# Transformer layer: self- and cross-attention, feed-forward block and routed experts

A Trainium2 kernel in raw Bass, and a series of changes to it. Each change is traced through the code, then its result is given.

The kernel runs phases over 2048 tokens: setup, normalisation, projections, three attentions, a feed-forward block and an expert mixture. A projection phase computes fp32 queries and, for self-attention, keys, splits them into three bf16 parts on the vector engine and the Pool, and stores the parts to DRAM. An attention phase walks batches and eight head pairs by a plan list that every compute engine follows: grains find score maxima, which are split, transposed and written into extra rows of QP, and score tiles then carry the subtraction into the exponential. The sync engine loads KP and QP batch by batch and counts the QP loads, and in self-attention the KP loads too, on qk_in. Rings of PSUM banks and small slots are handed over by counting semaphores, many of which start at a preset count so that the first waits pass.

## The inputs

The reference program's inputs, by name, type and shape:

~~~text
x: float32 [8, 256, 128]
ctx_1024: float32 [8, 1601, 128]
mask_Bx1x1xS2_ff0: float32 [8, 1, 1, 1601]
L0_attn_Wq: float32 [128, 128]
L0_attn_Wk: float32 [128, 128]
L0_attn_Wv: float32 [128, 128]
L0_attn_Wo: float32 [128, 128]
L0_attn_rel_emb: float32 [32, 16]
L0_xattn_cq_w: float32 [128, 128]
L0_xattn_cq_b: float32 [128]
L0_xattn_ck_w: float32 [128, 128]
L0_xattn_ck_b: float32 [128]
L0_xattn_cv_w: float32 [128, 128]
L0_xattn_cv_b: float32 [128]
L0_xattn_co_w: float32 [128, 128]
L0_xattn_co_b: float32 [128]
L0_xattn_co_g: float32 [128]
L0_xattn_co_be: float32 [128]
L0_xattn_sq_w: float32 [128, 128]
L0_xattn_sq_b: float32 [128]
L0_xattn_sk_w: float32 [128, 128]
L0_xattn_sk_b: float32 [128]
L0_xattn_sv_w: float32 [128, 128]
L0_xattn_sv_b: float32 [128]
L0_xattn_so_w: float32 [128, 128]
L0_xattn_so_b: float32 [128]
L0_xattn_so_g: float32 [128]
L0_xattn_so_be: float32 [128]
L0_xattn_fi_w: float32 [128, 512]
L0_xattn_fi_b: float32 [512]
L0_xattn_fo_w: float32 [512, 128]
L0_xattn_fo_b: float32 [128]
L0_xattn_fo_g: float32 [128]
L0_xattn_fo_be: float32 [128]
L0_ffn_w_gate: float32 [128, 8]
L0_ffn_w_gate_up: float32 [8, 128, 1024]
L0_ffn_w_down: float32 [8, 512, 128]
~~~

## The kernel

This version passes the check below. Parts that the changes do not touch are left out, as marked.

~~~python
import numpy as np
import concourse.bass as bass
from concourse import mybir
from contextlib import ExitStack
F32 = mybir.dt.float32
BF16 = mybir.dt.bfloat16
U32 = mybir.dt.uint32
ALU = mybir.AluOpType
ACT = mybir.ActivationFunctionType
AX = mybir.AxisListType
B, S, D = 8, 256, 128
H, HD = 16, 8
NCTX = 1601
TOK = B * S
NT = TOK // 128
QT = S // 128
PAIRS = H // 2
TERMS_Q = (0, 0, 0, 1, 1, 2)
TERMS_K = (0, 1, 2, 0, 1, 0)
TROWS = 2 * HD
ROW_M, ROW_MASK = TROWS * len(TERMS_Q), TROWS * len(TERMS_Q) + 3
K_RUNS = ((0, 3), (3 * TROWS, 2), (5 * TROWS, 1))
ONES = float(np.array([0x3F803F80], np.uint32).view(np.float32)[0])
SCALE = float(HD) ** -0.5
FF = 512
FT = FF // 128
E = 8
EPS = 1e-5
NBUCKET = 32
NREL = 2 * S - 1
BW = S + 128
CTX_TILES = (NCTX + 127) // 128
LAST_BATCH = B - 1
# ... lines 34 to 44 left out
class Build:
# ... lines 46 to 50 left out
    def sb(self, name, shape, dt=F32, stack=None):
        self.names += 1
        return (stack or self.stack).enter_context(self.nc.sbuf_tensor(f"{name}_{self.names}", shape, dt))
    def sem(self, name, stack):
        self.names += 1
        if not self.sems:
            stack.callback(self.clear)
        self.sems.append(self.nc.alloc_semaphore(f"{name}_{self.names}"))
        return self.sems[-1]
# ... lines 60 to 63 left out
def allocate(k):
# ... lines 65 to 83 left out
    k.BANK = [k.stack.enter_context(nc.psum_tensor(f"bank{i}", [128, 512], F32)) for i in range(8)]
    k.RING = [bank[:, :] for bank in k.BANK]
    k.PO, k.PX = k.BANK[6], k.BANK[7]
    def dram(name, shape, dt):
        return nc.dram_tensor(name, shape, dt, kind="Internal")
# ... lines 89 to 94 left out
ROW = {n: i for i, n in enumerate(["cv_b", "co_b", "co_g", "co_be", "sv_b", "so_b", "so_g", "so_be",
                                   "fo_b", "fo_g", "fo_be"])}
COL = {"cq": 0, "ck": 1, "sq": 2, "sk": 3, "fi": 4}
WQ = {"A": 0, "C": 2, "S": 4}
def permuted(ap):
    return ap.rearrange("a (p s d) -> a s d p", p=PAIRS, s=2)
def zeros(k, shape):
    return bass.AP(tensor=k.ins["zeros"].tensor, offset=0, ap=[[0, n] for n in shape] + [[1, TOK // 2]])
def phase_setup(k):
    nc, I = k.nc, k.ins
    with ExitStack() as st:
# ... lines 106 to 135 left out
        def _(sp):
            for dst, src in loads:
                sp.dma_start(dst, src).then_inc(loaded, 16)
            sp.wait_ge(dve, 11)
            sp.dma_start(k.dU.ap().rearrange("a h n -> h a n"), fu[:, :, :]).then_inc(stored, 16)
            sp.dma_start(k.dV.ap(), fv[:, :]).then_inc(stored, 16)
            sp.wait_ge(filled, 3)
            sp.dma_start(k.QP[ROW_M:ROW_M + 3, :, :, :].rearrange("r p s n -> r (p s) n").bitcast(F32),
                         zeros(k, [3, 2 * PAIRS])).then_inc(stored, 16)
            sp.wait_ge(stored, 48)
        @block.gpsimd
        def _(pl):
            nc.gpsimd.memset(k.QP[96:128, :, :, :].bitcast(F32), ONES).then_inc(filled, 1)
            nc.gpsimd.memset(k.KP[96:128, :, :].bitcast(F32), 0.0).then_inc(filled, 1)
            pl.wait_ge(filled, 2)
            nc.gpsimd.memset(k.KP[96:99, :, :].bitcast(F32), ONES).then_inc(filled, 1)
        @block.vector
        def _(v):
            nc.vector.memset(k.HALF[:, :], -0.5)
            nc.vector.memset(k.QP[0:96, :, :, :].bitcast(F32), 0.0)
            v.wait_ge(loaded, n_loads)
            nc.vector.tensor_copy(k.ID[:, :], const[:, 0:128])
            nc.vector.tensor_copy(k.SEL[:, :], const[:, 256:])
            for i in range(4):
                nc.vector.tensor_copy(k.WQK[:, 2 + i, :].rearrange("a (s d p) -> a s d p", s=2, d=HD),
                                      permuted(qk[:, i, :])).then_inc(dve, 1)
            nc.vector.tensor_copy(k.FLIP[:, :], const[:, 128:256])
            nc.vector.tensor_copy(k.IDB[:, :], const[:, 0:128]).then_inc(dve, 1)
            for i in range(4):
# ... lines 165 to 191 left out
        def _(pe):
            pe.wait_ge(loaded, n_loads)
            for i in range(2):
                nc.tensor.matmul(k.RING[i][0:H, 0:NREL], emb[:, :], hot[:, i, :],
                                 start=True, stop=True).then_inc(table, 1)
            for i in range(4):
                last = nc.tensor.transpose(k.RING[2][:, 128 * i:128 * (i + 1)], raw[:, i, :], const[:, 0:128])
            last.then_inc(w_t, 1)
            pe.wait_ge(dve, 6)
            for i in range(8):
                last = nc.tensor.matmul(k.RING[3][:, i:i + 1], prow[0:1, i, :], const[0:1, 0:1],
                                        start=True, stop=True)
            last.then_inc(bias_t, 1)
def phase_norm(k, src, dst, then_transpose=True):
    nc = k.nc
    with ExitStack() as st:
# ... lines 208 to 216 left out
        def _(v):
            for t in range(NT):
                nc.vector.bn_stats(k.STAT[:, t, :], src[:, t, :]).then_inc(stats, 1)
            for t in range(NT):
                v.wait_ge(stats, t + 1)
                nc.vector.bn_aggr(k.MV[:, t, :], k.STAT[:, t, :]).then_inc(meanvar, 1)
            v.wait_ge(meanvar, NT)
            nc.vector.tensor_scalar(k.RSTD[:, :], k.MV[:, :, 1], EPS, None, ALU.add).then_inc(eps_added, 1)
            v.wait_ge(rstd, 1)
            for t in range(NT):
                nc.vector.tensor_scalar(dst[:, t, :], src[:, t, :], k.MV[:, t, 0:1], k.RSTD[:, t:t + 1],
                                        ALU.subtract, ALU.mult).then_inc(normed, 1)
        @block.gpsimd
        def _(pl):
            pl.wait_ge(eps_added, 1)
            nc.gpsimd.tensor_tensor(k.RSTD[:, :], k.RSTD[:, :], k.HALF[:, :], ALU.pow).then_inc(rstd, 1)
        @block.tensor
        def _(pe):
            for g in range(NT // 4):
                pe.wait_ge(normed, 4 * (g + 1))
                for j in range(4):
                    last = nc.tensor.transpose(k.RING[g][:, 128 * j:128 * (j + 1)], dst[:, 4 * g + j, :], k.ID[:, :])
                last.then_inc(turned, 1)
        @block.scalar
        def _(act):
            for g in range(NT // 4):
                act.wait_ge(turned, g + 1)
                nc.scalar.activation(k.XT[:, 512 * g:512 * (g + 1)], k.RING[g], ACT.Copy)
def split_parts(eng, ns, sem, base, parts, x):
    ns.tensor_copy(parts[0], x).then_inc(sem, 1)
    eng.wait_ge(sem, base + 1)
    ns.tensor_tensor(x, x, parts[0], ALU.subtract).then_inc(sem, 1)
    eng.wait_ge(sem, base + 2)
    ns.tensor_copy(parts[1], x).then_inc(sem, 1)
    eng.wait_ge(sem, base + 3)
    ns.tensor_tensor(parts[2], x, parts[1], ALU.subtract).then_inc(sem, 1)
def phase_projections(k, name, bq, bk, bv, keys):
    nc = k.nc
    wq, n = WQ[name], {"A": 0, "C": 1, "S": 2}[name]
    items = [(what, c) for c in range(4) for what in ("qk" if keys else "q")]
    with ExitStack() as st:
        xf = k.sb("xf", [128, 4, 512], stack=st)
        parts = k.sb("parts", [128, 2, 3, TOK], BF16, stack=st)
        mask = k.sb("mask", [B, NCTX], stack=st) if name == "C" else None
        mparts = k.sb("mparts", [B, 3, NCTX], BF16, stack=st) if name == "C" else None
        projected = k.sem("projected", st)
        copied = k.sem("copied", st)
        split = [k.sem("split_even", st), k.sem("split_odd", st)]
        v_ready = k.sem("v_ready", st)
        stored = k.sem("stored", st)
        mask_in = k.sem("mask_in", st)
        mask_split = k.sem("mask_split", st)
        block = st.enter_context(nc.Block())
        @block.tensor
        def _(pe):
            for i, (what, c) in enumerate(items):
                if i >= 4:
                    pe.wait_ge(copied, i - 3)
                nc.tensor.matmul(k.RING[4 + i % 4], k.WQK[:, wq + (what == "k"), :], k.XT[:, 512 * c:512 * (c + 1)],
                                 start=True, stop=True).then_inc(projected, 1)
            for g in range(NT // 4 if keys else 0):
                for j in range(4):
                    t = 4 * g + j
                    last = nc.tensor.matmul(k.RING[g][:, 128 * j:128 * (j + 1)], k.XT[:, 128 * t:128 * (t + 1)],
                                            k.WVO[:, wq, :], start=True, stop=True)
                last.then_inc(v_ready, 1)
        @block.scalar
        def _(act):
            for i, (what, c) in enumerate(items):
                act.wait_ge(projected, i + 1)
                if i >= 4:
                    act.wait_ge(split[i % 2], 4 * (i // 2 - 1))
                bias = (bq if what == "q" else bk)
                nc.scalar.activation(xf[:, i % 4, :], k.RING[4 + i % 4], ACT.Identity,
                                     bias=k.COLS[:, bias:bias + 1] if bias is not None else 0.0,
                                     scale=SCALE if what == "q" else 1.0).then_inc(copied, 1)
        def split_items(eng, ns, odd):
            for i, (what, c) in enumerate(items):
                if i % 2 == odd:
                    eng.wait_ge(copied, i + 1)
                    split_parts(eng, ns, split[odd], 4 * (i // 2),
                                [parts[:, int(what == "k"), a, 512 * c:512 * (c + 1)] for a in range(3)], xf[:, i % 4, :])
        @block.vector
        def _(v):
            split_items(v, nc.vector, 0)
            for g in range(NT // 4 if keys else 0):
                v.wait_ge(v_ready, g + 1)
                src = k.RING[g].rearrange("p (t d) -> p t d", t=4)
                if bv is None:
                    nc.vector.tensor_copy(k.VN[:, 4 * g:4 * g + 4, :], src)
                else:
                    nc.vector.tensor_tensor(k.VN[:, 4 * g:4 * g + 4, :], src,
                                            k.ROWS[:, bv:bv + 1, :].broadcast_to([128, 4, D]), ALU.add)
            if name == "C":
                v.wait_ge(mask_in, 16)
                split_parts(v, nc.vector, mask_split, 0, [mparts[:, a, :] for a in range(3)], mask[:, :])
        @block.gpsimd
        def _(pl):
            split_items(pl, nc.gpsimd, 1)
        @block.sync
        def _(sp):
            if name == "C":
                sp.dma_start(mask[:, :], k.ins["mask"].rearrange("b x y n -> (b x y) n")).then_inc(mask_in, 16)
            made = 0
            if name != "A":
                sp.dma_start(k.QP[ROW_M:ROW_M + 3, :, :, :].rearrange("r p s n -> r (p s) n").bitcast(F32),
                         zeros(k, [3, 2 * PAIRS])).then_inc(stored, 16)
                made += 1
            if name == "S":
                sp.dma_start(k.KP[ROW_MASK:ROW_MASK + 3, :, :].bitcast(F32), zeros(k, [3, PAIRS])).then_inc(stored, 16)
                made += 1
            for i, (what, c) in enumerate(items):
                sp.wait_ge(split[i % 2], 4 * (i // 2 + 1))
                dram = (k.dQ if what == "q" else k.dK)[n].ap().rearrange("a s d p n -> (s d p) a n")
                sp.dma_start(dram[:, :, 512 * c:512 * (c + 1)],
                             parts[:, int(what == "k"), :, 512 * c:512 * (c + 1)]).then_inc(stored, 16)
                made += 1
            if name == "C":
                sp.wait_ge(mask_split, 4)
                sp.dma_start(k.dMask.ap(), mparts[:, :, :]).then_inc(stored, 16)
                made += 1
            sp.wait_ge(stored, 16 * made)
def phase_load_bias(k):
    nc = k.nc
    with ExitStack() as st:
        flipped = [t[:, :, :].bitcast(BF16).rearrange("p t d -> p (t d)")[:, 0:H // 2 * BW] for t in (k.Y, k.CA)]
        loaded, turned, taken = k.sem("loaded", st), k.sem("turned", st), k.sem("taken", st)
# ... lines 344 to 347 left out
        def _(sp):
            for half in range(2):
                src = bass.AP(tensor=k.dV.ap().tensor, offset=half * H // 2 * NREL,
                              ap=[[1, 128], [NREL, H // 2], [1, BW]])
                sp.dma_start(flipped[half].rearrange("p (h c) -> p h c", h=H // 2), src).then_inc(loaded, 16)
            for a in range(3):
                src = bass.AP(tensor=k.dU.ap().tensor, offset=a * H * NREL, ap=[[1, 128], [NREL, H], [1, BW]])
                sp.dma_start(k.U[:, a, :, :], src).then_inc(loaded, 16)
            sp.wait_ge(loaded, 80)
        @block.tensor
        def _(pe):
            pe.wait_ge(loaded, 80)
            for i, (half, a) in enumerate(pieces):
                if i >= 2:
                    pe.wait_ge(taken, i - 1)
                nc.tensor.matmul(k.RING[i % 2], k.FLIP[:, :], flipped[half][:, a:a + 512], start=True, stop=True).then_inc(turned, 1)
        @block.scalar
        def _(act):
            for i, (half, a) in enumerate(pieces):
                act.wait_ge(turned, i + 1)
                o = half * (H // 2 * BW) + a
                nc.scalar.copy(out[:, o:o + 512], k.RING[i % 2]).then_inc(taken, 1)
def ring_slot(i, size, period):
    if i >= size:
        return i % size, size
    return i, i + period - max(n for n in range(period) if n % size == i)
def cross_plan(p):
    T, G, LEAD = CTX_TILES, 4 * QT * 2, 3
    rounds = {1: [("T", i, 0) for i in range(4)], 2: [("K", i, 0) for i in range(4)],
              3: [("V", 0, 0), ("V", 1, 0)], 4: [("V", 2, 0), ("V", 3, 0)]}.get(p, [])
    rounds = [("norm", 0, 0)] + rounds[:2] + [("m", 0, 2)] + rounds[2:]
    plan = []
    for j in range(T):
        t = j + LEAD
        plan.append(("s", t % T, 1 + t // T))
        if j % 2 == 0 and j // 2 < len(rounds):
            plan.append(rounds[j // 2])
        if j % 2 == 1 or j == T - 1:
            plan.append(("v", j // 2, 1))
        plan += [("g", g, 3) for g in range(G * j // T, G * (j + 1) // T)]
    return plan + [("o", 0, 1), ("neg", 0, 3)]
def self_plan(p):
    return [("norm", 0, 0), ("s", 0, 2), ("s", 1, 2), ("v", 0, 1), ("o", 0, 1), ("g", 0, 5), ("m", 0, 3), ("g", 1, 5),
            ("neg", 0, 5)]
def phase_attention(k, name):
    nc = k.nc
    cross, bias = name == "C", name == "A"
    T = CTX_TILES if cross else QT
    N = NCTX if cross else S
    rows = [min(128, N - 128 * t) for t in range(T)]
    CW = (NCTX + 3) // 4
    chunks = [(c * CW, min(CW, N - c * CW)) for c in range(4)]
    grains = ([(s, qt, a, w) for s in range(2) for qt in range(QT) for a, w in chunks]
              if cross else [(s, None, 0, N) for s in range(2)])
    G = len(grains)
    NV = (T + 1) // 2
    NP = 8 if cross else 4
    GRAIN_BANKS, SCORE_BANKS, PM = (k.BANK[0:3], k.BANK[3:6], k.PX) if cross else (k.BANK[0:2], k.BANK[3:6], k.BANK[2])
    NG = len(GRAIN_BANKS)
    EARLY = 3 if cross else 5
    fours = [list(range(t, min(t + 4, T))) for t in range(0, T, 4)]
    LOADS = len(K_RUNS) + 1
    QK_LOADS = 2 * len(TERMS_Q) + (0 if cross else len(K_RUNS))
    EXP0, PV0, READ0, ONE, SPLIT0, MT0 = 8, 8, 8, 1, 16, 4
    with ExitStack() as st:
        VP = k.sb("VP", [128, PAIRS, T, 2, HD + 1], stack=st)
        PT = k.sb("PT", [128, NP, 2 * S], stack=st) if cross else k.XT[:, :].rearrange("p (r n) -> p r n", r=NP)
        OT = k.sb("OT", [128, 2, S], stack=st)
        MG = k.sb("MG", [128, 4, 4, 4], stack=st)
        MN = k.sb("MN", [128, 4, 4], stack=st)
        MP = k.sb("MP", [128, 4, 4, 3], BF16, stack=st)
        REC = k.sb("REC", [128, QT, 2], stack=st)
        TOUCH = k.sb("TOUCH", [1, 8], stack=st)
        ZERO = k.sb("ZERO", [128, 1], stack=st)
        JUNK = k.sb("JUNK", [128, 4, S], BF16, stack=st) if bias else None
        if cross:
            CN = k.sb("CN", [128, T, D], stack=st)
            CT = k.sb("CT", [128, T * 128], stack=st)
            KF = k.sb("KF", [128, 2, CW], stack=st)
            KPARTS = k.sb("KPARTS", [128, 3, N], BF16, stack=st)
        def sem(n):
            return k.sem(n, st)
        m_ready, m_read = sem("m_ready"), sem("m_read")
        neg_ready, max_split, m_turned, m_rows = sem("neg_ready"), sem("max_split"), sem("m_turned"), sem("m_rows")
        s_ready, exp_done, pv_done = sem("s_ready"), sem("exp_done"), sem("pv_done")
        o_read, sums_turned, rec_done, sums_done = sem("o_read"), sem("sums_turned"), sem("rec_done"), sem("sums_done")
        qk_in = sem("qk_in")
        vp_ready, psum_cleared, vp_cleared = sem("vp_ready"), sem("psum_cleared"), sem("vp_cleared")
        vn_cleared = sem("vn_cleared")
        if cross:
            ctx_in, ctx_turned, ctx_t_taken = sem("ctx_in"), sem("ctx_turned"), sem("ctx_t_taken")
            k_made, k_taken, k_split, k_stored = sem("k_made"), sem("k_taken"), sem("k_split"), sem("k_stored")
            v_made, v_taken = sem("v_made"), sem("v_taken")
            kp_in = [sem(f"kp_in{p}") for p in range(PAIRS)]
        block = st.enter_context(nc.Block())
        def units(b, p, per, extra=0):
            return b * (PAIRS * per) + (p * per + extra)
        def shift(b, p, by):
            return (b, p + by) if p + by < PAIRS else (b + 1, p + by - PAIRS)
        def plan(b, p, last):
            items = []
            for what, i, ahead in (cross_plan(p) if cross else self_plan(p)):
# ... lines 450 to 454 left out
            return items
        def all_steps(eng, step):
            for p in range(-EARLY, 0):
                step(0, p, False)
# ... lines 459 to 467 left out
        def _(pe):
            pe.sem_inc(pv_done, PV0)
            pe.sem_inc(m_turned, MT0)
            px_user = {}
            def px_round(user, bank="PX"):
                if bank in px_user:
                    pe.wait_ge(*px_user[bank])
                px_user[bank] = user
            def keys(p, b, a, n):
# ... lines 477 to 479 left out
            def grain(b, p, g):
                s, qt, a, w = grains[g]
                slot, ago = ring_slot(p * G + g, NG, PAIRS * G)
                bank = GRAIN_BANKS[slot]
                pe.wait_ge(m_read, units(b, p, G, g - ago + 1 + READ0))
                if p == 0 and g == 0:
                    pe.wait_ge(qk_in, b * (16 * QK_LOADS) + 16 * QK_LOADS)
                if cross:
                    if g == 0:
# ... lines 489 to 497 left out
            def score_tile(b, p, t):
                if t == 0:
                    pe.wait_ge(m_rows, units(b, p, 1, 1))
                slot, ago = ring_slot(p * T + t, 3, PAIRS * T)
                bank = SCORE_BANKS[slot]
                pe.wait_ge(exp_done, units(b, p, T, t - ago + 1 + EXP0))
                n = rows[t]
                last = nc.tensor.matmul(bank[0:n, :], keys(p, b, 128 * t, n),
# ... lines 506 to 512 left out
            def values(b, p, i):
                tiles = [t for t in (2 * i, 2 * i + 1) if t < T]
                pe.wait_ge(exp_done, units(b, p, T, tiles[-1] + 1 + EXP0))
                if i == 0:
                    pe.wait_ge(o_read, units(b, p, 1, ONE))
                    pe.wait_ge(vp_ready, units(b, p, 1, 1))
                for t in tiles:
                    for s in range(2):
# ... lines 521 to 525 left out
            def max_rows(b, p):
                pe.wait_ge(max_split, units(b, p, 4, 4 + SPLIT0))
                px_round((m_rows, units(b, p, 1, 1)), "PX" if cross else "PM")
                out = PM[:, :].bitcast(BF16)
# ... lines 530 to 532 left out
            def head_sums(b, p):
                pe.wait_ge(o_read, units(b, p, 1, 1 + ONE))
                px_round((sums_done, units(b, p, 1, 1 + ONE)))
                for qt in range(QT):
# ... lines 537 to 539 left out
            def prepare(b, what, i):
# ... lines 541 to 549 left out
                elif what == "K":
# ... lines 551 to 553 left out
                    a, w = chunks[i]
                    nc.tensor.matmul(k.PX[:, 0:w], k.WQK[:, WQ["C"] + 1, :], CT[:, a:a + w],
                                     start=True, stop=True).then_inc(k_made, 1)
                else:
                    px_round((v_taken, done))
                    for j, t in enumerate(fours[i]):
                        m = rows[t]
                        last = nc.tensor.matmul(k.PX[0:m, 128 * j:128 * (j + 1)], CT[:, 128 * t:128 * t + m],
                                                k.WVO[:, WQ["C"], :], start=True, stop=True)
                    last.then_inc(v_made, 1)
            run = {"s": score_tile, "v": values, "g": grain, "m": lambda b, p, i: max_rows(b, p),
                   "norm": lambda b, p, i: head_sums(b, p)}
            def step(b, p, last):
                if p == 0:
                    if cross:
                        px_user["PX"] = (m_rows, units(b, 1, 1, 1))
                    else:
                        px_user["PX"], px_user["PM"] = (sums_done, units(b, 0, 1, ONE)), (m_rows, units(b, 2, 1, 1))
                for what, i, ub, up in plan(b, p, last):
                    if what in run:
                        run[what](ub, up, i)
                    elif what in ("T", "K", "V"):
                        prepare(ub, what, i)
            pe.wait_ge(psum_cleared, 2)
            for what, i in first_rounds:
                prepare(0, what, i)
            all_steps(pe, step)
        @block.scalar
        def _(act):
            act.sem_inc(exp_done, EXP0)
            act.sem_inc(o_read, ONE)
            def exponentials(b, p, t):
                act.wait_ge(s_ready, units(b, p, T, t + 1))
                unit, tile = divmod(p * T + t - NP, T)
                act.wait_ge(pv_done, b * (PAIRS * NV) + (unit * NV + tile // 2 + 1 + PV0))
                n = rows[t]
                nc.scalar.activation(PT[0:n, (p * T + t) % NP, :],
                                     SCORE_BANKS[ring_slot(p * T + t, 3, PAIRS * T)[0]][0:n, :],
                                     ACT.Exp).then_inc(exp_done, 1)
            def place_maxima(b, p):
                act.wait_ge(m_turned, units(b, p, 1, 1 + MT0))
                nc.scalar.copy(k.QP[ROW_M:ROW_M + 3, p, :, bass.ds(b * S, S)],
                               PM[:, :].bitcast(BF16)[ROW_M:ROW_M + 3, 0:2 * S].rearrange("r (s n) -> r s n", s=2)
                               ).then_inc(m_rows, 1)
            def read_sums(b, p):
                act.wait_ge(pv_done, units(b, p, NV, NV + PV0))
                act.wait_ge(sums_turned, units(b, p, 1, 0) + 1)
                nc.scalar.copy(OT[:, p % 2, :], k.PO[:, 0:S]).then_inc(o_read, 1)
            def take(b, what, i):
                if what == "T":
                    act.wait_ge(ctx_turned, b * 4 + (i + 1))
                    w = min(512, N - 512 * i)
                    nc.scalar.copy(CT[:, 512 * i:512 * i + w], k.PX[:, 0:w]).then_inc(ctx_t_taken, 1)
                else:
                    act.wait_ge(k_made, b * 4 + (i + 1))
                    act.wait_ge(k_split, b * 16 + (4 * (i - 1) + SPLIT0))
                    a, w = chunks[i]
                    nc.scalar.activation(KF[:, i % 2, 0:w], k.PX[:, 0:w], ACT.Identity,
                                         bias=k.COLS[:, COL["ck"]:COL["ck"] + 1]).then_inc(k_taken, 1)
            run = {"s": exponentials, "m": lambda b, p, i: place_maxima(b, p), "o": lambda b, p, i: read_sums(b, p)}
            def step(b, p, last):
                for what, i, ub, up in plan(b, p, last):
                    if what in run:
                        run[what](ub, up, i)
                    elif what in ("T", "K"):
                        take(ub, what, i)
            for what, i in first_rounds:
# ... lines 621 to 624 left out
        def _(v):
            v.sem_inc(m_read, READ0)
            v.sem_inc(sums_done, ONE)
            v.sem_inc(sums_turned, 1)
            nc.vector.memset(k.PO[:, :], 0.0).then_inc(psum_cleared, 1)
            nc.vector.memset(k.PX[:, :], 0.0).then_inc(psum_cleared, 1)
            def maxima(b, p, g):
                s, qt, a, w = grains[g]
                bank = GRAIN_BANKS[ring_slot(p * G + g, NG, PAIRS * G)[0]]
                if g == 0:
                    v.wait_ge(max_split, units(b, p, 4, SPLIT0 - 12))
                v.wait_ge(m_ready, units(b, p, G, g + 1))
                if cross:
                    nc.vector.tensor_reduce(MG[:, p % 4, 2 * s + qt, g % 4:g % 4 + 1], bank[:, 0:w],
# ... lines 639 to 651 left out
            def negate(b, p):
                v.wait_ge(m_read, units(b, p, G, G + READ0))
                if cross:
                    nc.vector.tensor_reduce(MN[:, p % 4, :], MG[:, p % 4, :, :], AX.X, ALU.max,
# ... lines 656 to 659 left out
            def divide(b, p):
                v.wait_ge(sums_turned, units(b, p, 1, 1 + 1))
                sums = k.PX[:, 0:32 * QT].rearrange("p (q c) -> p q c", q=QT)[:, :, 0:2 * (HD + 1)]
                sums = sums.rearrange("p q (s c) -> p q s c", s=2)
                nc.vector.reciprocal(REC[:, :, :], sums[:, :, :, HD]).then_inc(rec_done, 1)
                v.wait_ge(rec_done, units(b, p, 1, 1))
                out = k.CA[:, bass.ds(b * QT, QT), 16 * p:16 * (p + 1)].rearrange("p q (s c) -> p q s c", s=2)
                nc.vector.tensor_tensor(out, sums[:, :, :, 0:HD],
                                        REC[:, :, :].unsqueeze(3).broadcast_to([128, QT, 2, HD]),
                                        ALU.mult).then_inc(sums_done, 1)
            def take_values(b, i, first=False):
                v.wait_ge(v_made, b * 4 + (i + 1))
# ... lines 672 to 679 left out
            def step(b, p, last):
                for what, i, ub, up in plan(b, p, last):
                    if what in run:
                        run[what](ub, up, i)
                    elif what == "V":
                        take_values(ub, i)
# ... lines 686 to 693 left out
        def _(pl):
# ... lines 695 to 699 left out
            def copy(out, x):
                zero = ZERO[:, :]
                while len(zero.shape) < len(x.shape):
                    zero = zero.unsqueeze(1)
                return nc.gpsimd.tensor_tensor(out, x, zero.broadcast_to(list(x.shape)), ALU.add)
            def split_maxima(b, p):
                pl.wait_ge(neg_ready, units(b, p, 1, 1))
                pl.wait_ge(m_turned, units(b, p, 1, MT0 - 3))
                x, parts = MN[:, p % 4, :], [MP[:, p % 4, :, a] for a in range(3)]
                copy(parts[0], x).then_inc(max_split, 1)
                pl.wait_ge(max_split, units(b, p, 4, 1 + SPLIT0))
                nc.gpsimd.tensor_tensor(x, x, parts[0], ALU.subtract).then_inc(max_split, 1)
                pl.wait_ge(max_split, units(b, p, 4, 2 + SPLIT0))
                copy(parts[1], x).then_inc(max_split, 1)
                pl.wait_ge(max_split, units(b, p, 4, 3 + SPLIT0))
                nc.gpsimd.tensor_tensor(parts[2], x, parts[1], ALU.subtract).then_inc(max_split, 1)
            def split_keys(b, i):
                pl.wait_ge(k_taken, b * 4 + (i + 1))
                a, w = chunks[i]
                x, parts, done = KF[:, i % 2, 0:w], [KPARTS[:, j, a:a + w] for j in range(3)], SPLIT0 - 4 + 4 * i
                copy(parts[0], x).then_inc(k_split, 1)
                pl.wait_ge(k_split, b * 16 + (done + 1))
                nc.gpsimd.tensor_tensor(x, x, parts[0], ALU.subtract).then_inc(k_split, 1)
                pl.wait_ge(k_split, b * 16 + (done + 2))
                copy(parts[1], x).then_inc(k_split, 1)
                pl.wait_ge(k_split, b * 16 + (done + 3))
                nc.gpsimd.tensor_tensor(parts[2], x, parts[1], ALU.subtract).then_inc(k_split, 1)
            def place_values(b, p):
                if cross:
                    copy(VP[:, p, :, :, 0:HD], k.VN[:, 0:T, 16 * p:16 * (p + 1)].rearrange("p t (s c) -> p t s c", s=2)
                         ).then_inc(vp_ready, 1)
# ... lines 731 to 733 left out
            def step(b, p, last):
                if p == PAIRS - 2 and not last:
                    if cross:
                        pl.wait_ge(v_taken, b * 4 + 8)
                    pl.wait_ge(pv_done, units(b, PAIRS - 2, NV, NV + PV0))
                    for slot in range(PAIRS - 1):
                        place_values(b + 1, slot)
                if p == PAIRS - 1 and not last:
                    pl.wait_ge(pv_done, units(b, PAIRS - 1, NV, NV + PV0))
                    place_values(b + 1, PAIRS - 1)
                for what, i, ub, up in plan(b, p, last):
                    if what == "K":
                        if i == 0:
                            pl.wait_ge(k_stored, b * 48 + 48)
                        split_keys(ub, i)
                    elif what == "neg":
                        split_maxima(ub, up)
# ... lines 751 to 760 left out
        def _(sp):
            which = {"A": 0, "C": 1, "S": 2}[name]
            dQ, dK = (d[which].ap().rearrange("a s d p n -> (a s d) p n") for d in (k.dQ, k.dK))
            def load_batch(b):
                tokens = bass.ds(b * S, S)
                if not cross:
                    for r, parts in K_RUNS:
                        sp.dma_start(k.KP[r:r + TROWS * parts, :, tokens],
                                     dK[0:TROWS * parts, :, tokens]).then_inc(qk_in, 16)
                for t, part in enumerate(TERMS_Q):
                    for s in range(2):
                        r, src = TROWS * t + HD * s, TROWS * part + HD * s
                        sp.dma_start(k.QP[r:r + HD, :, s, tokens], dQ[src:src + HD, :, tokens]).then_inc(qk_in, 16)
            if not cross:
                load_batch(0)
                with sp.Fori(0, B - 1) as b:
                    sp.wait_ge(qk_in, b * (16 * QK_LOADS) + 16 * QK_LOADS)
                    load_batch(b + 1)
                return
            ctx = k.ins["ctx"].rearrange("b n d -> (b n) d")
            dC = k.dC.ap().rearrange("b a s d p n -> (b a s d) p n")
            dM = k.dMask.ap().rearrange("b a n -> (b a) n")
            full = NCTX // 128
            per_batch = 3 * TROWS
            def load_context(b):
                sp.dma_start(CN[:, 0:full, :], ctx[bass.ds(b * NCTX, full * 128), :]
                             .rearrange("(t p) d -> p t d", p=128)).then_inc(ctx_in, 16)
                sp.dma_start(CN[0:rows[full], full, :],
                             ctx[bass.ds(b * NCTX + full * 128, rows[full]), :]).then_inc(ctx_in, 16)
            def store_parts(b):
                sp.wait_ge(k_split, b * 16 + (16 + SPLIT0 - 4))
                for a in range(3):
                    sp.dma_start(dC[bass.ds(b * per_batch + TROWS * a, TROWS), :, :].rearrange("r p n -> (r p) n"),
                                 KPARTS[:, a, :]).then_inc(k_stored, 16)
                sp.wait_ge(k_stored, b * 48 + 48)
            def load_keys(b, p):
                for r, parts in K_RUNS:
                    sp.dma_start(k.KP[r:r + TROWS * parts, p, 0:N],
                                 dC[bass.ds(b * per_batch, TROWS * parts), p, :]).then_inc(kp_in[p], 16)
                sp.dma_start(k.KP[ROW_MASK:ROW_MASK + 3, p, 0:N], dM[bass.ds(b * 3, 3), :]).then_inc(kp_in[p], 16)
            load_context(0)
            load_batch(0)
            store_parts(0)
            for p in range(PAIRS):
                load_keys(0, p)
            with sp.Fori(0, LAST_BATCH) as b:
                sp.wait_ge(ctx_turned, b * 4 + 4)
                load_context(b + 1)
                sp.wait_ge(qk_in, b * (16 * QK_LOADS) + 16 * QK_LOADS)
                load_batch(b + 1)
                store_parts(b + 1)
                for p in range(PAIRS):
                    sp.wait_ge(s_ready, units(b, p, T, T))
                    load_keys(b + 1, p)
def phase_output(k, o_weight, o_bias, residual, gain, beta, ffn=False):
    nc = k.nc
    with ExitStack() as st:
        CT = k.sb("CT", [128, 2, 512], stack=st)
        GE = k.sb("GE", [128, 2, FT, 512], stack=st) if ffn else None
        HS = k.sb("HS", [128, NT, D], stack=st)
        SQ = k.sb("SQ", [128, NT], stack=st)
# ... lines 822 to 825 left out
        NG = NT // 4
        block = st.enter_context(nc.Block())
        @block.tensor
        def _(pe):
# ... lines 830 to 863 left out
            if gain is not None:
                for g in range(NG):
                    pe.wait_ge(done, g + 1)
                    for j in range(4):
                        last = nc.tensor.transpose(k.RING[g][:, 128 * j:128 * (j + 1)], k.Y[:, 4 * g + j, :], k.ID[:, :])
                    last.then_inc(turned, 1)
        @block.scalar
        def _(act):
            for g in range(NG):
                if ffn:
                    if g >= 2:
                        act.wait_ge(projected, g - 1)
                    for f in range(FT):
                        i = FT * g + f
                        act.wait_ge(ca_turned, i + 1)
                        nc.scalar.activation(GE[:, g % 2, f, :], k.RING[i % 4], ACT.Gelu,
                                             bias=k.COLS[:, COL["fi"] + f:COL["fi"] + f + 1]).then_inc(ca_taken, 1)
                else:
                    act.wait_ge(ca_turned, g + 1)
                    if g >= 2:
                        act.wait_ge(projected, g - 1)
                    nc.scalar.copy(CT[:, g % 2, :], k.RING[g % 2]).then_inc(ca_taken, 1)
            if gain is not None:
                for g in range(NG):
                    act.wait_ge(turned, g + 1)
                    nc.scalar.copy(k.XT[:, 512 * g:512 * (g + 1)], k.RING[g])
        @block.vector
        def _(v):
# ... lines 892 to 905 left out
            if gain is not None:
# ... lines 907 to 912 left out
                for g in range(NG):
# ... lines 914 to 922 left out
                    nc.vector.tensor_tensor(k.Y[:, four, :], HS[:, four, :],
                                            k.ROWS[:, beta:beta + 1, :].broadcast_to([128, 4, D]),
                                            ALU.add).then_inc(done, 1)
                if ffn:
                    v.wait_ge(done, NG)
                    nc.vector.tensor_tensor(k.X[:, :, :], k.X[:, :, :], k.Y[:, :, :], ALU.add)
        @block.gpsimd
        def _(pl):
            if gain is not None:
                pl.wait_ge(eps_added, 1)
                nc.gpsimd.tensor_tensor(k.RSTD[:, :], k.RSTD[:, :], k.HALF[:, :], ALU.pow).then_inc(rstd, 1)
def phase_experts(k):
    nc = k.nc
    CH = 4
    with ExitStack() as st:
        WG = k.sb("WG", [128, E], stack=st)
        WU = k.sb("WU", [128, 2, 2 * FF], stack=st)
        WD = k.sb("WD", [128, 2, FT, D], stack=st)
        LG = k.sb("LG", [128, NT, E], stack=st)
        TOP = k.sb("TOP", [128, NT, 8], stack=st)
        IDX = k.sb("IDX", [128, NT, 8], U32, stack=st)
        IDXF = k.sb("IDXF", [128, NT, 2], stack=st)
        IOTA = k.sb("IOTA", [128, E], stack=st)
        ONE1 = k.sb("ONE1", [128, NT, E], stack=st)
        ONE2 = k.sb("ONE2", [128, NT, E], stack=st)
        MX = k.sb("MX", [128, NT], stack=st)
        DEN = k.sb("DEN", [128, NT], stack=st)
        SI = k.sb("SI", [128, 4, 512], stack=st)
        AC = k.sb("AC", [128, 2, FT, 512], stack=st)
# ... lines 952 to 955 left out
        Z = 4
# ... lines 957 to 959 left out
        PER = CH * FT
        @block.sync
        def _(sp):
            sp.dma_start(WG[:, :], k.ins["w_gate"]).then_inc(small_in, 16)
            sp.dma_start(IOTA[:, :], k.ins["iota"]).then_inc(small_in, 16)
            def load(e, slot):
                sp.dma_start(WU[:, slot, :], gu[bass.ds(e * D, D), :]).then_inc(w_in[slot], 16)
                sp.dma_start(WD[:, slot, :, :],
                             dn[bass.ds(e * FF, FF), :].rearrange("(f p) n -> p f n", p=128)).then_inc(w_in[slot], 16)
            load(0, 0)
            load(1, 1)
            with sp.Fori(0, E // 2 - 1) as i:
                for slot in range(2):
                    sp.wait_ge(down, i * (2 * CH) + CH * (slot + 1))
                    load(i * 2 + (slot + 2), slot)
            sp.wait_ge(added, E * CH + Z)
            sp.dma_start(k.out.rearrange("b (q p) d -> p (b q) d", p=128), k.X[:, :, :]).then_inc(out_done, 16)
            sp.wait_ge(out_done, 16)
        @block.tensor
        def _(pe):
            pe.wait_ge(small_in, 32)
            for t in range(NT):
                last = nc.tensor.matmul(k.PX[:, E * t:E * (t + 1)], k.XT[:, 128 * t:128 * (t + 1)], WG[:, :],
                                        start=True, stop=True)
            last.then_inc(logits, 1)
            def up(e, slot, c):
                for f in range(FT):
                    i = e * PER + (c * FT + f)
                    pe.wait_ge(silu_done, i - 1 + Z)
                    nc.tensor.matmul(k.RING[f % 2], WU[:, slot, 128 * f:128 * (f + 1)], k.XT[:, 512 * c:512 * (c + 1)],
                                     start=True, stop=True).then_inc(g_made, 1)
                    pe.wait_ge(act_done, i - 1 + Z)
                    nc.tensor.matmul(k.RING[2 + f % 2], WU[:, slot, FF + 128 * f:FF + 128 * (f + 1)],
                                     k.XT[:, 512 * c:512 * (c + 1)], start=True, stop=True).then_inc(u_made, 1)
            def down_products(e, slot, c):
                pe.wait_ge(act_done, e * PER + (c * FT + FT + Z))
                pe.wait_ge(added, e * CH + (c - 1 + Z))
                for j in range(4):
                    for f in range(FT):
                        last = nc.tensor.matmul(k.RING[4 + c % 2][:, 128 * j:128 * (j + 1)],
                                                AC[:, c % 2, f, 128 * j:128 * (j + 1)], WD[:, slot, f, :],
                                                start=(f == 0), stop=(f == FT - 1))
                last.then_inc(down, 1)
                return last
            with pe.Fori(0, E // 2) as i:
                for slot in range(2):
                    e = i * 2 + slot
                    pe.wait_ge(w_in[slot], i * 32 + 32)
                    up(e, slot, 0)
                    for c in range(CH):
                        if c + 1 < CH:
                            up(e, slot, c + 1)
                        down_products(e, slot, c)
        @block.scalar
        def _(act):
            act.sem_inc(silu_done, Z)
            act.wait_ge(step, 2)
            nc.scalar.activation(LG[:, :, :], LG[:, :, :], ACT.Exp).then_inc(exp_done, 1)
            with act.Fori(0, E) as e:
                for c in range(CH):
                    for f in range(FT):
                        i = e * PER + (c * FT + f)
                        act.wait_ge(g_made, i + 1)
                        act.wait_ge(act_done, i - 3 + Z)
                        nc.scalar.activation(SI[:, f, :], k.RING[f % 2], ACT.Silu).then_inc(silu_done, 1)
# ... lines 1025 to 1125 left out
def kernel(**inputs):
# ... lines 1127 to 1133 left out
    for name, a in data.items():
        arrays[f"in_{name}"] = a
        ins[name] = nc.dram_tensor(f"in_{name}", a.shape, _mybir.dt.from_np(a.dtype), kind="ExternalInput").ap()
    out = nc.dram_tensor("out", (B, S, D), F32, kind="ExternalOutput").ap()
# ... lines 1138 to 1141 left out
~~~

## The check

Each version is built for the chip and then run in the instruction-level simulator with its race detector on. The run must end, and the outputs must be finite and agree with the reference within bounds. A version can fail by a data race (a PSUM bank conflict among them), a semaphore race, a deadlock, NaN or inf, wrong values, a read of memory that it has not written, or a refusal by the build. The simulator fills memory that was never written with NaN and refuses most reads of bytes that still belong to an earlier tile.

## Change 1, to the kernel above

~~~diff
--- before.py
+++ after.py
@@ -772,10 +772,8 @@
                         r, src = TROWS * t + HD * s, TROWS * part + HD * s
                         sp.dma_start(k.QP[r:r + HD, :, s, tokens], dQ[src:src + HD, :, tokens]).then_inc(qk_in, 16)
             if not cross:
-                load_batch(0)
-                with sp.Fori(0, B - 1) as b:
-                    sp.wait_ge(qk_in, b * (16 * QK_LOADS) + 16 * QK_LOADS)
-                    load_batch(b + 1)
+                with sp.Fori(0, B) as b:
+                    load_batch(b)
                 return
             ctx = k.ins["ctx"].rearrange("b n d -> (b n) d")
             dC = k.dC.ap().rearrange("b a s d p n -> (b a s d) p n")
@@ -806,7 +804,6 @@
             with sp.Fori(0, LAST_BATCH) as b:
                 sp.wait_ge(ctx_turned, b * 4 + 4)
                 load_context(b + 1)
-                sp.wait_ge(qk_in, b * (16 * QK_LOADS) + 16 * QK_LOADS)
                 load_batch(b + 1)
                 store_parts(b + 1)
                 for p in range(PAIRS):
~~~

The change issues every batch's query and key loads without waiting on qk_in in between: the non-cross path becomes one loop over B, and the cross loop loses that wait. Two things are to be checked: whether qk_in reaching batch b's count in grain proves that all of batch b's rows have landed, and whether the waits left in the cross loop keep two calls of load_batch from being in flight together.

In self-attention `QK_LOADS` is 12 + 3 = 15, so one `load_batch` adds 240 to qk_in. `grain` reads batch b's KP and QP columns after `pe.wait_ge(qk_in, b * (16 * QK_LOADS) + 16 * QK_LOADS)`. The loop body is now only `load_batch(b)`, so batch 1's DMAs follow batch 0's with no wait between. The Trainium skill's DMA page says completion is not FIFO per issuing engine. Batch 0's twelve query loads and batch 1's three `K_RUNS` loads also make 15 × 16 = 240, with batch 0's key rows still missing. The wait for 240 can pass on either set: a semaphore race, and on a chip a read of absent keys.

In the cross loop, from trip 1 on, the preceding trip's `sp.wait_ge(s_ready, units(b, p, T, T))` at pair 7 follows the next batch's first grain, which has passed its qk_in wait. In trip 0 only k_split, k_stored and ctx_turned stand between the first two batches; none counts query loads. Phase "A" precedes this: only it uses setup's zeroed rows `QP[ROW_M:ROW_M + 3]` unrefilled (`if name != "A":`).

Verdict: it fails with a semaphore race.

Result: the version failed with a semaphore race.

~~~text
SemaphoreRace: PE (I-566) waits for semaphore $113 qk_in_84 >= 240, which can be met by SP (I-2567) (incremented it to 16), SP (I-2574) (incremented it to 32), SP (I-2581) (incremented it to 48), SP (I-2584) (incremented it to 64), SP (I-2595) (incremented it to 80), SP (I-2602) (incremented it to 96), SP (I-2609) (incremented it to 112), SP (I-2616) (incremented it to 128), SP (I-2623) (incremented it to 144), SP (I-2634) (incremented it to 160), SP (I-2645) (incremented it to 176), SP (I-2652) (incremented it to 192), SP (I-2659) (incremented it to 208), SP (I-2666) (incremented it to 224), SP (I-2677) (incremented it to 240) and also by SP (I-2584) (incremented it to 64), SP (I-2595) (incremented it to 80), SP (I-2602) (incremented it to 96), SP (I-2609) (incremented it to 112), SP (I-2616) (incremented it to 128), SP (I-2623) (incremented it to 144), SP (I-2634) (incremented it to 160), SP (I-2645) (incremented it to 176), SP (I-2652) (incremented it to 192), SP (I-2659) (incremented it to 208), SP (I-2666) (incremented it to 224), SP (I-2677) (incremented it to 240), SP (I-2567) (incremented it to 256), SP (I-2574) (incremented it to 272), SP (I-2581) (incremented it to 288): on hardware the wait may pass after either.
~~~

## Change 2, to the kernel above

~~~diff
--- before.py
+++ after.py
@@ -254,6 +254,8 @@
     nc = k.nc
     wq, n = WQ[name], {"A": 0, "C": 1, "S": 2}[name]
     items = [(what, c) for c in range(4) for what in ("qk" if keys else "q")]
+    owner = [int(i % 4 == 3) for i in range(len(items))]
+    turn = [owner[:i + 1].count(owner[i]) for i in range(len(items))]
     with ExitStack() as st:
         xf = k.sb("xf", [128, 4, 512], stack=st)
         parts = k.sb("parts", [128, 2, 3, TOK], BF16, stack=st)
@@ -261,7 +263,7 @@
         mparts = k.sb("mparts", [B, 3, NCTX], BF16, stack=st) if name == "C" else None
         projected = k.sem("projected", st)
         copied = k.sem("copied", st)
-        split = [k.sem("split_even", st), k.sem("split_odd", st)]
+        split = [k.sem("split_v", st), k.sem("split_pool", st)]
         v_ready = k.sem("v_ready", st)
         stored = k.sem("stored", st)
         mask_in = k.sem("mask_in", st)
@@ -285,16 +287,16 @@
             for i, (what, c) in enumerate(items):
                 act.wait_ge(projected, i + 1)
                 if i >= 4:
-                    act.wait_ge(split[i % 2], 4 * (i // 2 - 1))
+                    act.wait_ge(split[owner[i - 4]], 4 * turn[i - 4])
                 bias = (bq if what == "q" else bk)
                 nc.scalar.activation(xf[:, i % 4, :], k.RING[4 + i % 4], ACT.Identity,
                                      bias=k.COLS[:, bias:bias + 1] if bias is not None else 0.0,
                                      scale=SCALE if what == "q" else 1.0).then_inc(copied, 1)
-        def split_items(eng, ns, odd):
+        def split_items(eng, ns, which):
             for i, (what, c) in enumerate(items):
-                if i % 2 == odd:
+                if owner[i] == which:
                     eng.wait_ge(copied, i + 1)
-                    split_parts(eng, ns, split[odd], 4 * (i // 2),
+                    split_parts(eng, ns, split[which], 4 * (turn[i] - 1),
                                 [parts[:, int(what == "k"), a, 512 * c:512 * (c + 1)] for a in range(3)], xf[:, i % 4, :])
         @block.vector
         def _(v):
@@ -380,15 +382,15 @@
     for j in range(T):
         t = j + LEAD
         plan.append(("s", t % T, 1 + t // T))
-        if j % 2 == 0 and j // 2 < len(rounds):
-            plan.append(rounds[j // 2])
+        if j % 2 == 0 and 0 < j <= 2 * len(rounds):
+            plan.append(rounds[j // 2 - 1])
         if j % 2 == 1 or j == T - 1:
             plan.append(("v", j // 2, 1))
         plan += [("g", g, 3) for g in range(G * j // T, G * (j + 1) // T)]
     return plan + [("o", 0, 1), ("neg", 0, 3)]
 def self_plan(p):
-    return [("norm", 0, 0), ("s", 0, 2), ("s", 1, 2), ("v", 0, 1), ("o", 0, 1), ("g", 0, 5), ("m", 0, 3), ("g", 1, 5),
-            ("neg", 0, 5)]
+    return [("s", 0, 2), ("s", 1, 2), ("v", 0, 1), ("g", 0, 6), ("m", 0, 4), ("norm", 0, 0), ("o", 0, 1), ("g", 1, 6),
+            ("neg", 0, 6)]
 def phase_attention(k, name):
     nc = k.nc
     cross, bias = name == "C", name == "A"
@@ -404,11 +406,11 @@
     NP = 8 if cross else 4
     GRAIN_BANKS, SCORE_BANKS, PM = (k.BANK[0:3], k.BANK[3:6], k.PX) if cross else (k.BANK[0:2], k.BANK[3:6], k.BANK[2])
     NG = len(GRAIN_BANKS)
-    EARLY = 3 if cross else 5
+    EARLY = 3 if cross else 6
     fours = [list(range(t, min(t + 4, T))) for t in range(0, T, 4)]
     LOADS = len(K_RUNS) + 1
     QK_LOADS = 2 * len(TERMS_Q) + (0 if cross else len(K_RUNS))
-    EXP0, PV0, READ0, ONE, SPLIT0, MT0 = 8, 8, 8, 1, 16, 4
+    EXP0, PV0, READ0, ONE, SPLIT0, MT0 = 8, 8, 8, 1, 20, 4
     with ExitStack() as st:
         VP = k.sb("VP", [128, PAIRS, T, 2, HD + 1], stack=st)
         PT = k.sb("PT", [128, NP, 2 * S], stack=st) if cross else k.XT[:, :].rearrange("p (r n) -> p r n", r=NP)
@@ -423,7 +425,7 @@
         if cross:
             CN = k.sb("CN", [128, T, D], stack=st)
             CT = k.sb("CT", [128, T * 128], stack=st)
-            KF = k.sb("KF", [128, 2, CW], stack=st)
+            KF = k.sb("KF", [128, 4, CW], stack=st)
             KPARTS = k.sb("KPARTS", [128, 3, N], BF16, stack=st)
         def sem(n):
             return k.sem(n, st)
@@ -568,7 +570,7 @@
                     if cross:
                         px_user["PX"] = (m_rows, units(b, 1, 1, 1))
                     else:
-                        px_user["PX"], px_user["PM"] = (sums_done, units(b, 0, 1, ONE)), (m_rows, units(b, 2, 1, 1))
+                        px_user["PX"], px_user["PM"] = (sums_done, units(b, 0, 1, ONE)), (m_rows, units(b, 3, 1, 1))
                 for what, i, ub, up in plan(b, p, last):
                     if what in run:
                         run[what](ub, up, i)
@@ -606,9 +608,9 @@
                     nc.scalar.copy(CT[:, 512 * i:512 * i + w], k.PX[:, 0:w]).then_inc(ctx_t_taken, 1)
                 else:
                     act.wait_ge(k_made, b * 4 + (i + 1))
-                    act.wait_ge(k_split, b * 16 + (4 * (i - 1) + SPLIT0))
+                    act.wait_ge(k_split, b * 16 + (4 * (i - 3) + SPLIT0 - 4))
                     a, w = chunks[i]
-                    nc.scalar.activation(KF[:, i % 2, 0:w], k.PX[:, 0:w], ACT.Identity,
+                    nc.scalar.activation(KF[:, i, 0:w], k.PX[:, 0:w], ACT.Identity,
                                          bias=k.COLS[:, COL["ck"]:COL["ck"] + 1]).then_inc(k_taken, 1)
             run = {"s": exponentials, "m": lambda b, p, i: place_maxima(b, p), "o": lambda b, p, i: read_sums(b, p)}
             def step(b, p, last):
@@ -716,7 +718,7 @@
             def split_keys(b, i):
                 pl.wait_ge(k_taken, b * 4 + (i + 1))
                 a, w = chunks[i]
-                x, parts, done = KF[:, i % 2, 0:w], [KPARTS[:, j, a:a + w] for j in range(3)], SPLIT0 - 4 + 4 * i
+                x, parts, done = KF[:, i, 0:w], [KPARTS[:, j, a:a + w] for j in range(3)], SPLIT0 - 4 + 4 * i
                 copy(parts[0], x).then_inc(k_split, 1)
                 pl.wait_ge(k_split, b * 16 + (done + 1))
                 nc.gpsimd.tensor_tensor(x, x, parts[0], ALU.subtract).then_inc(k_split, 1)
~~~

The change gives three of four projection items to the vector engine, gives KF four slots, and reorders cross_plan and self_plan, with self-attention's grains six units ahead. Two things are to be checked: whether the counts that the sync engine awaits on split are reached, and only after the matching parts are written, and whether MG, MN, MP and PM are free when self_plan's order reuses them.

`owner` gives the Pool only items with `i % 4 == 3`. With keys there are 8 items: the vector engine splits 0, 1, 2, 4, 5 and 6 and adds 24 to `split[0]`; the Pool splits 3 and 7 and adds 8 to `split[1]`. The sync engine still executes `sp.wait_ge(split[i % 2], 4 * (i // 2 + 1))`.

For item 1, key chunk 0, that is `split[1]` at 4, which the Pool reaches by finishing item 3. Item 1's region, `parts[:, 1, :, 0:512]`, is written by the vector engine. The only earlier wait on `split[0]` was for 4, which is item 0. So the DMA to dK reads parts with nothing ordering it after the vector engine's `tensor_copy`: a data race. Item 5 holds a second fault, since it awaits 12 on a semaphore that ends at 8; the sync engine issues item 1's DMA first.

In self_plan, `SPLIT0 - 12` makes `maxima` await unit u - 4's split, `MT0 - 3` makes `split_maxima` await its transpose, and PM's recorded user is pair 3, just before pair 4. Those buffers are free.

Verdict: it fails with a data race.

Result: the version failed with a data race.

~~~text
RaceCondition: Single-core race (core 0)
READ(parts_48) without proper synchronization with prior op WRITE(parts_48) which is DVE instruction #82, but this READ is only synchronized with DVE instructions through #81. The current op is SDMA packets on HWDGE queue of SP (qSPDynamicHW) engines 0,1,2,3,4,5,6,7,8,9,10,11,12,13,14,15 (#15 on engine 0).
Prior Instruction I-358 : DVE TensorCopy wait:S[copied_50]>=2 out=[dt.bfloat16@parts_48_set+6144:[[12288, 128], [1, 512]]] in=[dt.float32@xf_47_set+512:[[2048, 128], [1, 512]]]  update:S[split_v_51]++1
[cut]
~~~

## Change 3, to the kernel above

This one passes the check and is taken as given; a later change starts from it.

~~~diff
--- before.py
+++ after.py
@@ -254,6 +254,8 @@
     nc = k.nc
     wq, n = WQ[name], {"A": 0, "C": 1, "S": 2}[name]
     items = [(what, c) for c in range(4) for what in ("qk" if keys else "q")]
+    owner = [int(i % 4 == 3) for i in range(len(items))]
+    turn = [owner[:i + 1].count(owner[i]) for i in range(len(items))]
     with ExitStack() as st:
         xf = k.sb("xf", [128, 4, 512], stack=st)
         parts = k.sb("parts", [128, 2, 3, TOK], BF16, stack=st)
@@ -261,7 +263,7 @@
         mparts = k.sb("mparts", [B, 3, NCTX], BF16, stack=st) if name == "C" else None
         projected = k.sem("projected", st)
         copied = k.sem("copied", st)
-        split = [k.sem("split_even", st), k.sem("split_odd", st)]
+        split = [k.sem("split_v", st), k.sem("split_pool", st)]
         v_ready = k.sem("v_ready", st)
         stored = k.sem("stored", st)
         mask_in = k.sem("mask_in", st)
@@ -285,16 +287,16 @@
             for i, (what, c) in enumerate(items):
                 act.wait_ge(projected, i + 1)
                 if i >= 4:
-                    act.wait_ge(split[i % 2], 4 * (i // 2 - 1))
+                    act.wait_ge(split[owner[i - 4]], 4 * turn[i - 4])
                 bias = (bq if what == "q" else bk)
                 nc.scalar.activation(xf[:, i % 4, :], k.RING[4 + i % 4], ACT.Identity,
                                      bias=k.COLS[:, bias:bias + 1] if bias is not None else 0.0,
                                      scale=SCALE if what == "q" else 1.0).then_inc(copied, 1)
-        def split_items(eng, ns, odd):
+        def split_items(eng, ns, which):
             for i, (what, c) in enumerate(items):
-                if i % 2 == odd:
+                if owner[i] == which:
                     eng.wait_ge(copied, i + 1)
-                    split_parts(eng, ns, split[odd], 4 * (i // 2),
+                    split_parts(eng, ns, split[which], 4 * (turn[i] - 1),
                                 [parts[:, int(what == "k"), a, 512 * c:512 * (c + 1)] for a in range(3)], xf[:, i % 4, :])
         @block.vector
         def _(v):
@@ -326,7 +328,7 @@
                 sp.dma_start(k.KP[ROW_MASK:ROW_MASK + 3, :, :].bitcast(F32), zeros(k, [3, PAIRS])).then_inc(stored, 16)
                 made += 1
             for i, (what, c) in enumerate(items):
-                sp.wait_ge(split[i % 2], 4 * (i // 2 + 1))
+                sp.wait_ge(split[owner[i]], 4 * turn[i])
                 dram = (k.dQ if what == "q" else k.dK)[n].ap().rearrange("a s d p n -> (s d p) a n")
                 sp.dma_start(dram[:, :, 512 * c:512 * (c + 1)],
                              parts[:, int(what == "k"), :, 512 * c:512 * (c + 1)]).then_inc(stored, 16)
@@ -380,15 +382,15 @@
     for j in range(T):
         t = j + LEAD
         plan.append(("s", t % T, 1 + t // T))
-        if j % 2 == 0 and j // 2 < len(rounds):
-            plan.append(rounds[j // 2])
+        if j % 2 == 0 and 0 < j <= 2 * len(rounds):
+            plan.append(rounds[j // 2 - 1])
         if j % 2 == 1 or j == T - 1:
             plan.append(("v", j // 2, 1))
         plan += [("g", g, 3) for g in range(G * j // T, G * (j + 1) // T)]
     return plan + [("o", 0, 1), ("neg", 0, 3)]
 def self_plan(p):
-    return [("norm", 0, 0), ("s", 0, 2), ("s", 1, 2), ("v", 0, 1), ("o", 0, 1), ("g", 0, 5), ("m", 0, 3), ("g", 1, 5),
-            ("neg", 0, 5)]
+    return [("s", 0, 2), ("s", 1, 2), ("v", 0, 1), ("g", 0, 6), ("m", 0, 4), ("norm", 0, 0), ("o", 0, 1), ("g", 1, 6),
+            ("neg", 0, 6)]
 def phase_attention(k, name):
     nc = k.nc
     cross, bias = name == "C", name == "A"
@@ -404,11 +406,11 @@
     NP = 8 if cross else 4
     GRAIN_BANKS, SCORE_BANKS, PM = (k.BANK[0:3], k.BANK[3:6], k.PX) if cross else (k.BANK[0:2], k.BANK[3:6], k.BANK[2])
     NG = len(GRAIN_BANKS)
-    EARLY = 3 if cross else 5
+    EARLY = 3 if cross else 6
     fours = [list(range(t, min(t + 4, T))) for t in range(0, T, 4)]
     LOADS = len(K_RUNS) + 1
     QK_LOADS = 2 * len(TERMS_Q) + (0 if cross else len(K_RUNS))
-    EXP0, PV0, READ0, ONE, SPLIT0, MT0 = 8, 8, 8, 1, 16, 4
+    EXP0, PV0, READ0, ONE, SPLIT0, MT0 = 8, 8, 8, 1, 20, 4
     with ExitStack() as st:
         VP = k.sb("VP", [128, PAIRS, T, 2, HD + 1], stack=st)
         PT = k.sb("PT", [128, NP, 2 * S], stack=st) if cross else k.XT[:, :].rearrange("p (r n) -> p r n", r=NP)
@@ -423,7 +425,7 @@
         if cross:
             CN = k.sb("CN", [128, T, D], stack=st)
             CT = k.sb("CT", [128, T * 128], stack=st)
-            KF = k.sb("KF", [128, 2, CW], stack=st)
+            KF = k.sb("KF", [128, 4, CW], stack=st)
             KPARTS = k.sb("KPARTS", [128, 3, N], BF16, stack=st)
         def sem(n):
             return k.sem(n, st)
@@ -568,7 +570,7 @@
                     if cross:
                         px_user["PX"] = (m_rows, units(b, 1, 1, 1))
                     else:
-                        px_user["PX"], px_user["PM"] = (sums_done, units(b, 0, 1, ONE)), (m_rows, units(b, 2, 1, 1))
+                        px_user["PX"], px_user["PM"] = (sums_done, units(b, 0, 1, ONE)), (m_rows, units(b, 3, 1, 1))
                 for what, i, ub, up in plan(b, p, last):
                     if what in run:
                         run[what](ub, up, i)
@@ -606,9 +608,9 @@
                     nc.scalar.copy(CT[:, 512 * i:512 * i + w], k.PX[:, 0:w]).then_inc(ctx_t_taken, 1)
                 else:
                     act.wait_ge(k_made, b * 4 + (i + 1))
-                    act.wait_ge(k_split, b * 16 + (4 * (i - 1) + SPLIT0))
+                    act.wait_ge(k_split, b * 16 + (4 * (i - 3) + SPLIT0 - 4))
                     a, w = chunks[i]
-                    nc.scalar.activation(KF[:, i % 2, 0:w], k.PX[:, 0:w], ACT.Identity,
+                    nc.scalar.activation(KF[:, i, 0:w], k.PX[:, 0:w], ACT.Identity,
                                          bias=k.COLS[:, COL["ck"]:COL["ck"] + 1]).then_inc(k_taken, 1)
             run = {"s": exponentials, "m": lambda b, p, i: place_maxima(b, p), "o": lambda b, p, i: read_sums(b, p)}
             def step(b, p, last):
@@ -716,7 +718,7 @@
             def split_keys(b, i):
                 pl.wait_ge(k_taken, b * 4 + (i + 1))
                 a, w = chunks[i]
-                x, parts, done = KF[:, i % 2, 0:w], [KPARTS[:, j, a:a + w] for j in range(3)], SPLIT0 - 4 + 4 * i
+                x, parts, done = KF[:, i, 0:w], [KPARTS[:, j, a:a + w] for j in range(3)], SPLIT0 - 4 + 4 * i
                 copy(parts[0], x).then_inc(k_split, 1)
                 pl.wait_ge(k_split, b * 16 + (done + 1))
                 nc.gpsimd.tensor_tensor(x, x, parts[0], ALU.subtract).then_inc(k_split, 1)
~~~

## Change 4, to the kernel above

~~~diff
--- before.py
+++ after.py
@@ -152,7 +152,7 @@
         @block.vector
         def _(v):
             nc.vector.memset(k.HALF[:, :], -0.5)
-            nc.vector.memset(k.QP[0:96, :, :, :].bitcast(F32), 0.0)
+            nc.vector.memset(k.QP[0:96, :, :, :].bitcast(F32), 0.0).then_inc(filled, 1)
             v.wait_ge(loaded, n_loads)
             nc.vector.tensor_copy(k.ID[:, :], const[:, 0:128])
             nc.vector.tensor_copy(k.SEL[:, :], const[:, 256:])
@@ -772,10 +772,9 @@
                         r, src = TROWS * t + HD * s, TROWS * part + HD * s
                         sp.dma_start(k.QP[r:r + HD, :, s, tokens], dQ[src:src + HD, :, tokens]).then_inc(qk_in, 16)
             if not cross:
-                load_batch(0)
-                with sp.Fori(0, B - 1) as b:
+                with sp.Fori(0, B) as b:
+                    load_batch(b)
                     sp.wait_ge(qk_in, b * (16 * QK_LOADS) + 16 * QK_LOADS)
-                    load_batch(b + 1)
                 return
             ctx = k.ins["ctx"].rearrange("b n d -> (b n) d")
             dC = k.dC.ap().rearrange("b a s d p n -> (b a s d) p n")
~~~

The change adds an increment of filled to the vector engine's memset of QP and rewrites the non-cross load loop as load_batch(b) followed by the qk_in wait. Two things are to be checked: whether each wait on filled still proves that the memsets it stands for have finished, and whether the qk_in wait keeps a second batch's loads from starting before the first batch's have landed.

In setup the Pool increments filled after each of three memsets: `k.QP[96:128`, `k.KP[96:128` and `k.KP[96:99`. Between the second and third stands `pl.wait_ge(filled, 2)`, which is meant to prove that the zeros in KP precede the ones in rows 96 to 98. The vector engine's memset of `k.QP[0:96` now adds a fourth increment, and it waits for nothing. The Pool's first memset and the vector engine's also sum to 2, so the wait can pass with the KP zeros unfinished. That is a semaphore race at the Pool's wait. `sp.wait_ge(filled, 3)` no longer proves the Pool's third memset, since the vector engine's increment can stand in for that one.

On a chip the bytes would survive: the skill's GPSIMD page gives partitions 96 to 111 to one core, which finishes its share of one instruction before it starts the next. The check's semaphore rule is what breaks.

The load loop holds. Each trip issues 15 loads worth 240 and then awaits `b * (16 * QK_LOADS) + 16 * QK_LOADS`, so batch b + 1 starts only after all of batch b has landed.

Verdict: it fails with a semaphore race.

Result: the version failed with a semaphore race.

~~~text
SemaphoreRace: Pool (I-74) waits for semaphore $106 filled_38 >= 2, which can be met by Pool (I-71) (incremented it to 1), Pool (I-72) (incremented it to 2) and also by Pool (I-71) (incremented it to 1), DVE (I-78) (incremented it to 3): on hardware the wait may pass after either.
~~~

## Change 5, on top of change 3

~~~diff
--- before.py
+++ after.py
@@ -375,9 +375,9 @@
     return i, i + period - max(n for n in range(period) if n % size == i)
 def cross_plan(p):
     T, G, LEAD = CTX_TILES, 4 * QT * 2, 3
-    rounds = {1: [("T", i, 0) for i in range(4)], 2: [("K", i, 0) for i in range(4)],
-              3: [("V", 0, 0), ("V", 1, 0)], 4: [("V", 2, 0), ("V", 3, 0)]}.get(p, [])
-    rounds = [("norm", 0, 0)] + rounds[:2] + [("m", 0, 2)] + rounds[2:]
+    rounds = {1: [("T", i, 0) for i in range(4)], 2: [("K", 0, 0), ("K", 1, 0)],
+              3: [("K", 2, 0), ("K", 3, 0)], 4: [("V", 0, 0), ("V", 1, 0)], 5: [("V", 2, 0), ("V", 3, 0)]}.get(p, [])
+    rounds = [("norm", 0, 0), ("m", 0, 2)] + rounds
     plan = []
     for j in range(T):
         t = j + LEAD
@@ -608,9 +608,9 @@
                     nc.scalar.copy(CT[:, 512 * i:512 * i + w], k.PX[:, 0:w]).then_inc(ctx_t_taken, 1)
                 else:
                     act.wait_ge(k_made, b * 4 + (i + 1))
-                    act.wait_ge(k_split, b * 16 + (4 * (i - 3) + SPLIT0 - 4))
+                    act.wait_ge(k_split, b * 16 + (4 * (i - 1) + SPLIT0))
                     a, w = chunks[i]
-                    nc.scalar.activation(KF[:, i, 0:w], k.PX[:, 0:w], ACT.Identity,
+                    nc.scalar.activation(KF[:, i % 2, 0:w], k.PX[:, 0:w], ACT.Identity,
                                          bias=k.COLS[:, COL["ck"]:COL["ck"] + 1]).then_inc(k_taken, 1)
             run = {"s": exponentials, "m": lambda b, p, i: place_maxima(b, p), "o": lambda b, p, i: read_sums(b, p)}
             def step(b, p, last):
@@ -718,7 +718,7 @@
             def split_keys(b, i):
                 pl.wait_ge(k_taken, b * 4 + (i + 1))
                 a, w = chunks[i]
-                x, parts, done = KF[:, i, 0:w], [KPARTS[:, j, a:a + w] for j in range(3)], SPLIT0 - 4 + 4 * i
+                x, parts, done = KF[:, i % 2, 0:w], [KPARTS[:, j, a:a + w] for j in range(3)], SPLIT0 - 4 + 4 * i
                 copy(parts[0], x).then_inc(k_split, 1)
                 pl.wait_ge(k_split, b * 16 + (done + 1))
                 nc.gpsimd.tensor_tensor(x, x, parts[0], ALU.subtract).then_inc(k_split, 1)
~~~

The change moves max_rows to the second round of every step, spreads the K and V rounds over pairs 2 to 5, and indexes KF by i % 2. Two things are to be checked: whether the wait on k_split keeps a KF slot from being overwritten before split_keys has finished with it, and whether all engines meet the PX rounds in one order that px_round's waits allow to finish.

`done = SPLIT0 - 4 + 4 * i` says that splitting chunk i carries k_split from 16b + 16 + 4i to four more, SPLIT0 being 20. The scalar engine's new wait, `4 * (i - 1) + SPLIT0`, is also 16b + 16 + 4i. It therefore writes `KF[:, i % 2, 0:w]` only after chunk i - 1 is split, and so after chunk i - 2, the slot's previous owner. For i = 0 the count is the end of the preceding batch. Writer and reader both index `i % 2`, so the Pool reads what was written.

The four compute engines walk the same cross_plan: norm at j = 2, m at 4, the others from 6, with p = 1 ending at 12 of T = 13. Step 7's last PX user is m for the next batch's pair 1, which step 0 records as `(m_rows, units(b, 1, 1, 1))`. max_rows of pair p + 2 needs the split from step p - 1's `("neg", 0, 3)`; score_tile first needs that pair's m_rows at j = 10. K ends in step 3, before step 5's first grain of the next batch; V ends in step 5, before the Pool's v_taken wait in step 6. Each of these waits points backward.

Verdict: it passes the check.

Result: the version passed the check.

## Change 6, to the kernel above

~~~diff
--- before.py
+++ after.py
@@ -373,9 +373,9 @@
     return i, i + period - max(n for n in range(period) if n % size == i)
 def cross_plan(p):
     T, G, LEAD = CTX_TILES, 4 * QT * 2, 3
-    rounds = {1: [("T", i, 0) for i in range(4)], 2: [("K", i, 0) for i in range(4)],
-              3: [("V", 0, 0), ("V", 1, 0)], 4: [("V", 2, 0), ("V", 3, 0)]}.get(p, [])
-    rounds = [("norm", 0, 0)] + rounds[:2] + [("m", 0, 2)] + rounds[2:]
+    rounds = {1: [("T", i, 0) for i in range(4)], 2: [("K", 0, 0), ("K", 1, 0)],
+              3: [("K", 2, 0), ("K", 3, 0)], 4: [("V", 0, 0), ("V", 1, 0)], 5: [("V", 2, 0), ("V", 3, 0)]}.get(p, [])
+    rounds = [("norm", 0, 0), ("m", 0, 2)] + rounds
     plan = []
     for j in range(T):
         t = j + LEAD
@@ -772,10 +772,9 @@
                         r, src = TROWS * t + HD * s, TROWS * part + HD * s
                         sp.dma_start(k.QP[r:r + HD, :, s, tokens], dQ[src:src + HD, :, tokens]).then_inc(qk_in, 16)
             if not cross:
-                load_batch(0)
-                with sp.Fori(0, B - 1) as b:
+                with sp.Fori(0, B) as b:
+                    load_batch(b)
                     sp.wait_ge(qk_in, b * (16 * QK_LOADS) + 16 * QK_LOADS)
-                    load_batch(b + 1)
                 return
             ctx = k.ins["ctx"].rearrange("b n d -> (b n) d")
             dC = k.dC.ap().rearrange("b a s d p n -> (b a s d) p n")
~~~

The change places max_rows right after head_sums in cross_plan, spreads the K and V rounds over pairs 2 to 5, and moves the non-cross qk_in wait after load_batch(b). Two things are to be checked: whether the users of PX still hand it over in one order on every engine, and whether qk_in can reach batch b's count only when batch b's loads have landed.

Every compute engine iterates the same cross_plan, so each meets norm at j = 0, m at j = 2 and the remaining rounds from j = 4; p = 1, with six rounds, ends at j = 10 of 13. `head_sums` gives PX back through sums_done, `max_rows` through m_rows, and the V rounds through v_taken. Step 7 has only norm and m, so its last user is m for the next batch's pair 1, exactly the `(m_rows, units(b, 1, 1, 1))` that step 0 records. max_rows of pair p + 2 awaits the split begun by step p - 1's `("neg", 0, 3)`, and score_tile first asks for its m_rows at j = 10. K now ends in step 3, and the next batch's first grain is in step 5; V ends in step 5, before the Pool's v_taken wait in step 6. The hand-over closes.

In self-attention `load_batch(b)` issues 15 DMAs worth 240. The following wait is for 240b + 240, so trip b + 1 issues nothing earlier. While trip b runs, qk_in cannot exceed 240b + 240, and `grain` awaits that very number, so every increment of batch b is needed.

Verdict: it passes the check.

Result: the version passed the check.
